# DLRM tower: embedding lookup, pairwise dot products and a three-layer MLP

A Trainium2 kernel in raw Bass, and a series of changes to it. Each change is traced through the code, then its result is given.

The kernel works on pairs of 128-sample tiles. Twelve 1000-row tables sit in SBUF as a high and a low part and are looked up by one-hot matmuls, with the vector engine building the one-hots from id rows; the other twenty features are gathered by indirect DMA and transposed on the tensor engine in chunks of four. The scalar engine moves both kinds into `rows_T`, the tensor engine forms each sample's 32 by 32 Gram matrix in `gram_ps`, and the vector engine turns it into `pairs` together with the dense features. The three layers of one pair are interleaved with the lookups of the next, and the two banks of `work_ps` hold chunks, transposed pairs and layer results in turn. Counting semaphores order all of it, with many thresholds from `at(i, o, per_pair, more)`, and the last pair is unrolled with its layers done tile by tile.

## The inputs

The reference program's inputs, by name, type and shape:

~~~text
dense_ctx: float32 [2048, 16]
ids: int32 [2048, 32]
tbl_0: float32 [1000, 128]
tbl_1: float32 [12500, 128]
tbl_2: float32 [1000, 128]
tbl_3: float32 [1000, 128]
tbl_4: float32 [1250, 128]
tbl_5: float32 [12500, 128]
tbl_6: float32 [125000, 128]
tbl_7: float32 [1000, 128]
tbl_8: float32 [1250, 128]
tbl_9: float32 [12500, 128]
tbl_10: float32 [1000, 128]
tbl_11: float32 [1000, 128]
tbl_12: float32 [1250, 128]
tbl_13: float32 [1000, 128]
tbl_14: float32 [12500, 128]
tbl_15: float32 [12500, 128]
tbl_16: float32 [1000, 128]
tbl_17: float32 [1000, 128]
tbl_18: float32 [12500, 128]
tbl_19: float32 [1000, 128]
tbl_20: float32 [1000, 128]
tbl_21: float32 [1000, 128]
tbl_22: float32 [1000, 128]
tbl_23: float32 [1000, 128]
tbl_24: float32 [1000, 128]
tbl_25: float32 [12500, 128]
tbl_26: float32 [12500, 128]
tbl_27: float32 [12500, 128]
tbl_28: float32 [1000, 128]
tbl_29: float32 [1000, 128]
tbl_30: float32 [1000, 128]
tbl_31: float32 [1000, 128]
W_top1: float32 [512, 512]
b_top1: float32 [512]
W_top2: float32 [512, 256]
b_top2: float32 [256]
W_top3: float32 [256, 1]
~~~

## The kernel

This version passes the check below.

~~~python
from contextlib import ExitStack
import concourse.bass as bass
from concourse import mybir
F32 = mybir.dt.float32
F32R = mybir.dt.float32r
I32 = mybir.dt.int32
ALU = mybir.AluOpType
ACT = mybir.ActivationFunctionType
P = 128
N_FEAT = 32
N_DENSE = 16
HALF = N_FEAT // 2
N_SEL = 12
SEL_ROWS = 1000
SEL_K = 8
SEL_P = SEL_ROWS // SEL_K
SEL_P16 = SEL_P // 16 * 16
K_HALF = SEL_K // 2
N_GATH = N_FEAT - N_SEL
CHUNK = 4
CHUNKS = [(c, min(CHUNK, N_GATH - c)) for c in range(0, N_GATH, CHUNK)]
NC = len(CHUNKS)
PAIR = 2 * P
Q = P // 4
UNITS = N_SEL // 2
UNIT_SLOTS = 2
HALF_SLOTS = 3
RAW_SLOTS = 4
def feature_slots(shapes):
    small = [f for f in range(N_FEAT) if shapes[f][0] == SEL_ROWS]
    selected = small[:N_SEL]
    return selected, [f for f in range(N_FEAT) if f not in selected]
def weight_rows(slots):
    def pair(a, b):
        i, j = sorted((slots[a], slots[b]))
        return i * N_FEAT - i * (i + 1) // 2 + j - i - 1
    n_pairs = N_FEAT * (N_FEAT - 1) // 2
    rows = []
    for g in range(HALF):
        for f in range(N_FEAT):
            h = f - HALF
            if f < HALF:
                rows.append(pair(f, g + HALF))
            elif h < g:
                rows.append(pair(f, g + HALF))
            elif h > g:
                rows.append(pair(g, h))
            else:
                rows.append(n_pairs + g)
    return rows
def dlrm_tower(nc, dense, ids, ids_selected, tables_selected, tables_gathered,
               w1, b1, w2, b2, w3, identity, row_numbers, upper_mask, out):
    n_samples = ids.shape[0]
    n_tiles = n_samples // P
    n_pairs = n_tiles // 2
    last = n_pairs - 1
    h1_n, h2_n = w2.shape
    K1, K2, K3 = w1.shape[0] // P, h1_n // P, h2_n // P
    assert n_pairs >= 3 and (K1, K2, K3) == (4, 4, 2) and NC == 5 and UNITS == 6 and n_pairs >= 4
    with ExitStack() as ctx:
        def sb(name, shape, dt=F32):
            return ctx.enter_context(nc.sbuf_tensor(name, shape, dt))
        def psum(name, shape, dt=F32):
            return ctx.enter_context(nc.psum_tensor(name, shape, dt))
        def sem(name):
            return ctx.enter_context(nc.semaphore(name))
        rows_T = sb("rows_T", [P, 2, P, N_FEAT])
        table_hi = sb("table_hi", [P, N_SEL, SEL_K, P], F32R)
        table_lo = sb("table_lo", [P, N_SEL, SEL_K, P], F32R)
        gathered = sb("gathered", [P, 2, N_GATH, P])
        onehot = sb("onehot", [P, HALF_SLOTS, K_HALF, 2, PAIR], F32R)
        id_rows = sb("id_rows", [P, UNIT_SLOTS, 2, PAIR], I32)
        tile_ids = sb("tile_ids", [P, n_tiles, N_GATH], I32)
        dense_sb = sb("dense_sb", [P, n_tiles, N_DENSE])
        ident = sb("ident", [P, P])
        row_no = sb("row_no", [P, SEL_K])
        mask = sb("mask", [P, HALF, HALF], I32)
        pairs = sb("pairs", [P, 2, N_FEAT, N_FEAT])
        w1_sb = sb("w1_sb", [P, K1, h1_n])
        w2_sb = sb("w2_sb", [P, K2, h2_n])
        vectors = sb("vectors", [P, K2 + 2 * K3])
        b1_sb, b2_sb, w3_sb = vectors[:, 0:K2], vectors[:, K2:K2 + K3], vectors[:, K2 + K3:]
        x0 = sb("x0", [P, K1, PAIR])
        x1 = sb("x1", [P, K2, PAIR])
        x2 = x0[:, 0:K3, :]
        y_sb = x1[:, 0, 0:2 * Q].rearrange("p (t s) -> p t s", t=2)
        raw_slots = [pairs[:, 0, :, :].rearrange("p g f -> p (g f)"),
                     pairs[:, 1, :, :].rearrange("p g f -> p (g f)"),
                     x0[:, :, :].rearrange("p k s -> p (k s)"),
                     x1[:, :, :].rearrange("p k s -> p (k s)")]
        def raw(f):
            return raw_slots[f % RAW_SLOTS]
        sel_ps = psum("sel_ps", [P, 2, 2, PAIR])
        gram_ps = psum("gram_ps", [P, 4 * 16 * N_FEAT])
        work_ps = psum("work_ps", [P, 2, CHUNK, P])
        chunk_bank = [0, 1, 1, 0, 0, 1, 0, 1, 0, 1]
        pairs_bank = [0, 1]
        def layer_ps(bank, n):
            return work_ps[:, bank, 2 * n:2 * n + 2, :].rearrange("p a s -> p (a s)")
        def doubles():
            return gram_ps[:, :].rearrange("p (s a g) -> p s a g", a=2, g=N_FEAT)
        def singles():
            return gram_ps[:, 0:P * N_FEAT // 4].rearrange("p (s g) -> p s g", g=N_FEAT)
        row_no_in = sem("row_no_in")
        ident_in = sem("ident_in")
        consts_in = sem("consts_in")
        weights_in = sem("weights_in")
        table_in = [sem(f"table_in{f}") for f in range(N_SEL)]
        id_row_in = [sem(f"id_row_in{s}") for s in range(UNIT_SLOTS)]
        first_ids_in = sem("first_ids_in")
        tile_ids_in = sem("tile_ids_in")
        chunk_in = [[sem(f"chunk_in{b}_{c}") for c in range(NC)] for b in range(2)]
        hi_ready = sem("hi_ready")
        table_ready = sem("table_ready")
        onehot_ready = sem("onehot_ready")
        onehot_used = sem("onehot_used")
        sel_moved = sem("sel_moved")
        chunk_turned = sem("chunk_turned")
        chunk_moved = sem("chunk_moved")
        gram_done = sem("gram_done")
        gram_read = sem("gram_read")
        pairs_merged = sem("pairs_merged")
        pairs_ready = sem("pairs_ready")
        x0_done = sem("x0_done")
        x0_ready = sem("x0_ready")
        x1_done = sem("x1_done")
        x1_ready = sem("x1_ready")
        x2_done = sem("x2_done")
        x2_ready = sem("x2_ready")
        y_done = sem("y_done")
        y_ready = sem("y_ready")
        out_stored = sem("out_stored")
        def at(i, o, per_pair, more=0):
            return i * per_pair + (o * per_pair + more)
        def out_rows(first):
            return out[:, bass.ds(first, PAIR)].rearrange("o (t q s) -> (o q) t s", t=2, q=4)
        def known_first(i, o):
            return isinstance(i, int) and i + o == 0
        block = ctx.enter_context(nc.Block())
        @block.sync
        def _(sp):
            def load_id_rows(i, o, u):
                slot = u % UNIT_SLOTS
                if u >= UNIT_SLOTS:
                    sp.wait_ge(onehot_ready, at(i, o, 2 * UNITS, 2 * (u - UNIT_SLOTS + 1)))
                elif not known_first(i, o):
                    sp.wait_ge(onehot_ready, at(i, o - 1, 2 * UNITS, 2 * (u + UNITS - UNIT_SLOTS + 1)))
                rows = ids_selected[2 * u:2 * u + 2, bass.ds(at(i, o, PAIR), PAIR)]
                sp.dma_start(id_rows[:, slot, :, :], rows.unsqueeze(0).broadcast_to([P, 2, PAIR])
                             ).then_inc(id_row_in[slot], 16)
            def load_table(f):
                if f >= RAW_SLOTS:
                    sp.wait_ge(table_ready, f - RAW_SLOTS + 1)
                sp.dma_start(raw(f)[0:SEL_P16, :], tables_selected[f, 0:SEL_P16, :]).then_inc(table_in[f], 16)
                sp.dma_start(raw(f)[SEL_P16:SEL_P, :], tables_selected[f, SEL_P16:SEL_P, :]
                             ).then_inc(table_in[f], 16)
            sp.dma_start(row_no[:, :], row_numbers).then_inc(row_no_in, 16)
            load_id_rows(0, 0, 0)
            load_table(0)
            load_table(1)
            load_id_rows(0, 0, 1)
            load_table(2)
            sp.dma_start(ident[:, :], identity).then_inc(ident_in, 16)
            load_table(3)
            for u in range(2, UNITS):
                load_table(2 * u)
                load_id_rows(0, 0, u)
                load_table(2 * u + 1)
            sp.dma_start(mask[:, :, :], upper_mask).then_inc(consts_in, 16)
            for q in range(4):
                sp.dma_start(dense_sb[32 * q:32 * q + 32, :, :],
                             dense.rearrange("(t s q) k -> q s t k", s=P // 4, q=4)[q]).then_inc(consts_in, 16)
            for src, dst in ((w1.rearrange("(k p) n -> p k n", p=P), w1_sb[:, :, :]),
                             (w2.rearrange("(k p) n -> p k n", p=P), w2_sb[:, :, :]),
                             (w3, w3_sb[:, :]), (b1, b1_sb[:, :]), (b2, b2_sb[:, :])):
                sp.dma_start(dst, src).then_inc(weights_in, 16)
            with sp.Fori(0, n_pairs - 1) as i:
                for u in range(UNITS):
                    load_id_rows(i, 1, u)
            sp.wait_ge(out_stored, n_pairs * 16)
        @block.gpsimd
        def _(pool):
            for p in range(n_pairs):
                for t in range(2):
                    if p == 0 and t == 0:
                        pool.wait_ge(first_ids_in, 16)
                    elif p == 0:
                        pool.wait_ge(tile_ids_in, 16)
                    for c, (first, n) in enumerate(CHUNKS):
                        if p > 0:
                            pool.wait_ge(chunk_turned, 2 * NC * (p - 1) + NC * t + c + 1)
                        pool.nop(nofuse=True)
                        for g in range(first, first + n):
                            slot_id = tile_ids[:, 2 * p + t, g:g + 1]
                            nc.gpsimd.indirect_dma_start(
                                gathered[:, t, g, :], None, tables_gathered[g],
                                bass.IndirectOffsetOnAxis(ap=slot_id, axis=0)).then_inc(chunk_in[t][c], 16)
        @block.tensor
        def _(pe):
            def turn(i, o, cc, bank=None):
                t, c = divmod(cc, NC)
                first, n = CHUNKS[c]
                pe.wait_ge(chunk_in[t][c], at(i, o, 16 * n, 16 * n))
                first_pair = known_first(i, o)
                if bank is not None:
                    pe.wait_ge(chunk_moved, at(i, o, 2 * NC, cc))
                elif cc == 1 and not first_pair:
                    pe.wait_ge(sel_moved, at(i, o, UNITS, 2))
                elif cc in (3, 5) and not first_pair:
                    pe.wait_ge(x0_ready, at(i, o - 1, 2, 1 if cc == 3 else 2))
                elif cc in (6, 7) and not first_pair:
                    pe.wait_ge(x1_ready, at(i, o - 1, 2, cc - 5))
                elif cc >= 2:
                    earlier = max(b for b in range(cc) if chunk_bank[b] == chunk_bank[cc])
                    pe.wait_ge(chunk_moved, at(i, o, 2 * NC, earlier + 1))
                for g in range(n):
                    last_op = nc.tensor.transpose(work_ps[:, chunk_bank[cc] if bank is None else bank, g, :], gathered[:, t, first + g, :],
                                                  ident[:, :])
                last_op.then_inc(chunk_turned, 1)
            def select(i, o, u):
                for h in range(2):
                    pe.wait_ge(onehot_ready, at(i, o, 2 * UNITS, 2 * u + h + 1))
                    if h == 0 and u >= 2:
                        pe.wait_ge(sel_moved, at(i, o, UNITS, u - 1))
                    elif h == 0 and not known_first(i, o):
                        pe.wait_ge(sel_moved, at(i, o - 1, UNITS, UNITS + u - 1))
                    for e in range(2):
                        for kk in range(K_HALF):
                            k = h * K_HALF + kk
                            for part in (table_hi, table_lo):
                                last_op = nc.tensor.matmul(sel_ps[:, u % 2, e, :], part[0:SEL_P, 2 * u + e, k, :],
                                                           onehot[0:SEL_P, (2 * u + h) % HALF_SLOTS, kk, e, :],
                                                           start=(e == 0 and k == 0 and part is table_hi),
                                                           stop=(e == 1 and k == SEL_K - 1 and part is table_lo))
                    last_op.then_inc(onehot_used, 1)
            def gram_waits(i, o, t):
                pe.wait_ge(chunk_moved, at(i, o, 2 * NC, NC * (t + 1)))
                pe.wait_ge(sel_moved, at(i, o, UNITS, UNITS))
                if not (known_first(i, o) and t == 0):
                    pe.wait_ge(gram_read, at(i, o, 2, t))
            def gram_doubles(t):
                for s in range(P // 4):
                    for j in range(2):
                        rows = rows_T[:, t, 4 * s + 2 * j:4 * s + 2 * j + 2, :].rearrange("p a g -> p (a g)")
                        last_op = nc.tensor.matmul(gram_ps[64 * j:64 * j + 64, 64 * s:64 * s + 64], rows, rows,
                                                   start=True, stop=True)
                last_op.then_inc(gram_done, 1)
            def gram_singles(t):
                for s in range(P // 4):
                    for j in range(4):
                        rows = rows_T[:, t, 4 * s + j, :]
                        last_op = nc.tensor.matmul(singles()[32 * j:32 * j + 32, s, :], rows, rows,
                                                   start=True, stop=True)
                last_op.then_inc(gram_done, 1)
            def turn_pairs(i, o, t, bank):
                pe.wait_ge(pairs_ready, at(i, o, 2, t + 1))
                for k in range(K1):
                    g = HALF + k * (P // N_FEAT)
                    last_op = nc.tensor.transpose(
                        work_ps[:, bank, k, :],
                        pairs[:, t, g:g + P // N_FEAT, :].rearrange("p g f -> p (g f)"), ident[:, :])
                last_op.then_inc(x0_done, 1)
            def layer3(i, o, bank=1):
                pe.wait_ge(x2_ready, at(i, o, 1, 1))
                for k in range(K3):
                    samples = x2[:, k, :].rearrange("p (t q s) -> p q t s", t=2, q=4)
                    for q in range(4):
                        last_op = nc.tensor.matmul(
                            work_ps[32 * q:32 * q + 32, bank, 0, 0:2 * Q].rearrange("p (t s) -> p t s", t=2),
                            w3_sb[:, k:k + 1].to_broadcast([P, 32]), samples[:, q, :, :],
                            start=(k == 0), stop=(k == K3 - 1))
                last_op.then_inc(y_done, 1)
            def layer1(i, o, m):
                for n in range(2):
                    for k in range(K1):
                        first = (2 * m + n) * P
                        last_op = nc.tensor.matmul(layer_ps(m, n), w1_sb[:, k, first:first + P],
                                                   x0[:, k, :], start=(k == 0), stop=(k == K1 - 1))
                last_op.then_inc(x1_done, 1)
            def layer2(i, o):
                pe.wait_ge(x1_ready, at(i, o, 2, 2))
                for n in range(K3):
                    for k in range(K2):
                        last_op = nc.tensor.matmul(layer_ps(0, n), w2_sb[:, k, n * P:(n + 1) * P],
                                                   x1[:, k, :], start=(k == 0), stop=(k == K2 - 1))
                last_op.then_inc(x2_done, 1)
            def to_first_gram(i, o):
                turn(i, o, 0)
                select(i, o, 2)
                turn(i, o, 1)
                pe.wait_ge(chunk_moved, at(i, o, 2 * NC, 1))
                turn_pairs(i, o - 1, 0, pairs_bank[0])
                select(i, o, 3)
                turn(i, o, 2)
                turn(i, o, 3)
                select(i, o, 4)
                pe.wait_ge(chunk_moved, at(i, o, 2 * NC, 3))
                turn_pairs(i, o - 1, 1, pairs_bank[1])
                turn(i, o, 4)
                select(i, o, 5)
                turn(i, o, 5)
                for m in range(2):
                    pe.wait_ge(chunk_moved, at(i, o, 2 * NC, 5 + m))
                    layer1(i, o - 1, m)
                gram_waits(i, o, 0)
                gram_doubles(0)
                turn(i, o, 6)
                turn(i, o, 7)
            for u in range(UNITS):
                pe.wait_ge(table_ready, 2 * u + 2)
                select(0, 0, u)
                if u == 1:
                    pe.wait_ge(ident_in, 16)
                for cc in ((), (0,), (1, 2), (3, 4), (5,), (6, 7))[u]:
                    turn(0, 0, cc)
            gram_waits(0, 0, 0)
            gram_doubles(0)
            select(0, 1, 0)
            turn(0, 0, 8)
            turn(0, 0, 9)
            select(0, 1, 1)
            gram_waits(0, 0, 1)
            gram_singles(1)
            pe.wait_ge(weights_in, 80)
            with pe.Fori(0, n_pairs - 2) as i:
                to_first_gram(i, 1)
                select(i, 2, 0)
                turn(i, 1, 8)
                turn(i, 1, 9)
                select(i, 2, 1)
                pe.wait_ge(chunk_moved, at(i, 1, 2 * NC, 9))
                layer2(i, 0)
                gram_waits(i, 1, 1)
                gram_singles(1)
                layer3(i, 0)
            def layer1_tile(t):
                pe.wait_ge(x0_ready, 2 * last + t + 1)
                for n in range(K2):
                    for k in range(K1):
                        last_op = nc.tensor.matmul(work_ps[:, 1 - t, n, :], w1_sb[:, k, n * P:(n + 1) * P],
                                                   x0[:, k, t * P:(t + 1) * P],
                                                   start=(k == 0), stop=(k == K1 - 1))
                last_op.then_inc(x1_done, 1)
            def layer2_tile(t):
                pe.wait_ge(x1_ready, 2 * last + t + 1)
                for n in range(K3):
                    for k in range(K2):
                        last_op = nc.tensor.matmul(work_ps[:, 1 - t, n, :], w2_sb[:, k, n * P:(n + 1) * P],
                                                   x1[:, k, t * P:(t + 1) * P],
                                                   start=(k == 0), stop=(k == K2 - 1))
                last_op.then_inc(x2_done, 1)
            def layer3_tile(t):
                pe.wait_ge(x2_ready, last + t + 1)
                for k in range(K3):
                    for q in range(4):
                        first = t * P + q * Q
                        last_op = nc.tensor.matmul(work_ps[32 * q:32 * q + 32, 1 - t, K3, 0:Q],
                                                   w3_sb[:, k:k + 1].to_broadcast([P, 32]),
                                                   x2[:, k, first:first + Q],
                                                   start=(k == 0), stop=(k == K3 - 1))
                last_op.then_inc(y_done, 1)
            to_first_gram(0, last)
            pe.wait_ge(chunk_moved, 2 * NC * last + 7)
            layer2(0, last - 1)
            turn(0, last, 8, 1)
            layer3(0, last - 1, 0)
            turn(0, last, 9, 1)
            pe.wait_ge(y_ready, last)
            turn_pairs(0, last, 0, 0)
            gram_waits(0, last, 1)
            gram_singles(1)
            layer1_tile(0)
            turn_pairs(0, last, 1, 0)
            layer1_tile(1)
            layer2_tile(0)
            layer2_tile(1)
            layer3_tile(0)
            layer3_tile(1)
        @block.scalar
        def _(act):
            def move_chunk(i, o, cc, bank=None):
                t, c = divmod(cc, NC)
                first, n = CHUNKS[c]
                act.wait_ge(chunk_turned, at(i, o, 2 * NC, cc + 1))
                nc.scalar.activation(
                    rows_T[:, t, :, N_SEL + first:N_SEL + first + n],
                    work_ps[:, chunk_bank[cc] if bank is None else bank, 0:n, :].rearrange("p f s -> p s f"), ACT.Copy).then_inc(chunk_moved, 1)
            def move_unit(i, o, u):
                if u == 0 and not known_first(i, o):
                    act.wait_ge(gram_done, at(i, o, 2))
                act.wait_ge(onehot_used, at(i, o, 2 * UNITS, 2 * u + 2))
                nc.scalar.activation(rows_T[:, :, :, 2 * u:2 * u + 2].rearrange("p t s e -> p (t s) e"),
                                     sel_ps[:, u % 2, :, :].rearrange("p e s -> p s e"), ACT.Copy
                                     ).then_inc(sel_moved, 1)
            def move_x0(i, o, t, bank):
                act.wait_ge(x0_done, at(i, o, 2, t + 1))
                nc.scalar.activation(
                    x0[:, :, t * P:(t + 1) * P].rearrange("p k (s q) -> p k q s", q=4),
                    work_ps[:, bank, :, :].rearrange("p k (q s) -> p k q s", q=4), ACT.Copy).then_inc(x0_ready, 1)
            def move_x1(i, o, m):
                act.wait_ge(x1_done, at(i, o, 2, m + 1))
                if m == 0 and not known_first(i, o):
                    act.wait_ge(out_stored, at(i, o, 16))
                for n in range(2 * m, 2 * m + 2):
                    last_op = nc.scalar.activation(x1[:, n, :], layer_ps(m, n % 2), ACT.Relu,
                                                   bias=b1_sb[:, n:n + 1])
                last_op.then_inc(x1_ready, 1)
            def move_x2(i, o):
                act.wait_ge(x2_done, at(i, o, 1, 1))
                for n in range(K3):
                    last_op = nc.scalar.activation(x2[:, n, :], layer_ps(0, n), ACT.Relu,
                                                   bias=b2_sb[:, n:n + 1])
                last_op.then_inc(x2_ready, 1)
            def move_y(i, o, bank=1):
                act.wait_ge(y_done, at(i, o, 1, 1))
                nc.scalar.activation(y_sb, work_ps[:, bank, 0, 0:2 * Q].rearrange("p (t s) -> p t s", t=2),
                                     ACT.Copy).then_inc(y_ready, 1)
                act.wait_ge(y_ready, at(i, o, 1, 1))
                act.dma_start(out_rows(at(i, o, PAIR)), y_sb[0:P:32, :, :]).then_inc(out_stored, 16)
            def to_first_gram(i, o):
                move_chunk(i, o, 0)
                move_unit(i, o, 2)
                move_chunk(i, o, 1)
                move_x0(i, o - 1, 0, pairs_bank[0])
                move_unit(i, o, 3)
                move_chunk(i, o, 2)
                move_chunk(i, o, 3)
                move_unit(i, o, 4)
                move_x0(i, o - 1, 1, pairs_bank[1])
                move_chunk(i, o, 4)
                move_unit(i, o, 5)
                move_chunk(i, o, 5)
                move_x1(i, o - 1, 0)
                move_x1(i, o - 1, 1)
            def step_and_next(i, o):
                to_first_gram(i, o)
                for cc in range(6, 2 * NC):
                    move_chunk(i, o, cc)
                move_x2(i, o - 1)
                move_unit(i, o + 1, 0)
                move_y(i, o - 1)
                move_unit(i, o + 1, 1)
            act.dma_start(tile_ids[:, 0, :], ids[0:P, :]).then_inc(first_ids_in, 16)
            act.dma_start(tile_ids[:, 1:, :], ids[P:, :].rearrange("(t p) g -> p t g", p=P)
                          ).then_inc(tile_ids_in, 16)
            def split_table(f):
                act.wait_ge(table_in[f], 32)
                nc.scalar.activation(table_hi[0:SEL_P, f, :, :].rearrange("p k d -> p (k d)"),
                                     raw(f)[0:SEL_P, :], ACT.Copy).then_inc(hi_ready, 1)
            split_table(0)
            split_table(1)
            for u in range(UNITS):
                if u + 1 < UNITS:
                    split_table(2 * u + 2)
                    split_table(2 * u + 3)
                move_unit(0, 0, u)
                for cc in ((), (0,), (1, 2), (3, 4), (5,), (6, 7))[u]:
                    move_chunk(0, 0, cc)
            move_chunk(0, 0, 8)
            move_chunk(0, 0, 9)
            move_unit(0, 1, 0)
            move_unit(0, 1, 1)
            act.wait_ge(weights_in, 80)
            step_and_next(0, 1)
            with act.Fori(0, n_pairs - 3) as i:
                step_and_next(i, 2)
            to_first_gram(0, last)
            move_chunk(0, last, 6)
            move_chunk(0, last, 7)
            move_x2(0, last - 1)
            move_chunk(0, last, 8, 1)
            move_y(0, last - 1, 0)
            move_chunk(0, last, 9, 1)
            def move_x1_tile(t):
                act.wait_ge(x1_done, 2 * last + t + 1)
                if t == 0:
                    act.wait_ge(out_stored, 16 * last)
                for n in range(K2):
                    last_op = nc.scalar.activation(x1[:, n, t * P:(t + 1) * P], work_ps[:, 1 - t, n, :],
                                                   ACT.Relu, bias=b1_sb[:, n:n + 1])
                last_op.then_inc(x1_ready, 1)
            def move_x2_tile(t):
                act.wait_ge(x2_done, last + t + 1)
                for n in range(K3):
                    last_op = nc.scalar.activation(x2[:, n, t * P:(t + 1) * P], work_ps[:, 1 - t, n, :],
                                                   ACT.Relu, bias=b2_sb[:, n:n + 1])
                last_op.then_inc(x2_ready, 1)
            def move_y_tile(t):
                act.wait_ge(y_done, last + t + 1)
                nc.scalar.activation(y_sb[:, t, :], work_ps[:, 1 - t, K3, 0:Q], ACT.Copy).then_inc(y_ready, 1)
            move_x0(0, last, 0, 0)
            move_x0(0, last, 1, 0)
            move_x1_tile(0)
            move_x1_tile(1)
            move_x2_tile(0)
            move_x2_tile(1)
            move_y_tile(0)
            move_y_tile(1)
            act.wait_ge(y_ready, last + 2)
            act.dma_start(out_rows(last * PAIR), y_sb[0:P:32, :, :]).then_inc(out_stored, 16)
        @block.vector
        def _(dve):
            def compare(i, o, u, halves=(0, 1)):
                slot = u % UNIT_SLOTS
                dve.wait_ge(id_row_in[slot], at(i, o, 16 * UNITS // UNIT_SLOTS, 16 * (u // UNIT_SLOTS + 1)))
                for h in halves:
                    if not (known_first(i, o) and 2 * u + h < HALF_SLOTS):
                        dve.wait_ge(onehot_used, at(i, o, 2 * UNITS, 2 * u + h - HALF_SLOTS + 1))
                    for kk in range(K_HALF):
                        k = h * K_HALF + kk
                        for e in range(2):
                            last_op = nc.vector.tensor_scalar(onehot[:, (2 * u + h) % HALF_SLOTS, kk, e, :],
                                                              id_rows[:, slot, e, :], row_no[:, k:k + 1], None,
                                                              ALU.is_equal)
                    last_op.then_inc(onehot_ready, 1)
            def turn_doubles(i, o, q):
                if q == 0:
                    dve.wait_ge(gram_done, at(i, o, 2, 1))
                quadrant = slice(32 * q, 32 * q + 32)
                last_op = nc.vector.transpose(pairs[quadrant, 0, :, :],
                                              doubles()[quadrant, :, q % 2, :].rearrange("p s g -> p g s"))
                if q == 3:
                    last_op.then_inc(gram_read, 1)
            def turn_singles(i, o):
                dve.wait_ge(gram_done, at(i, o, 2, 2))
                nc.vector.transpose(pairs[:, 1, :, :], singles().rearrange("p s g -> p g s")
                                    ).then_inc(gram_read, 1)
            def merge_pairs(i, o, t):
                dve.wait_ge(gram_read, at(i, o, 2, t + 1))
                dve.nop(nofuse=True)
                nc.vector.copy_predicated(pairs[:, t, HALF:, HALF:], mask[:, :, :], pairs[:, t, 0:HALF, 0:HALF]
                                          ).then_inc(pairs_merged, 1)
                dve.wait_ge(pairs_merged, at(i, o, 2, t + 1))
                diagonal = pairs[:, t, HALF:, :].rearrange("p g f -> p (g f)")[:, HALF::N_FEAT + 1]
                nc.vector.tensor_copy(diagonal, dense_sb[:, bass.ds(at(i, o, 2, t), 1), :].rearrange(
                    "p t k -> p (t k)")).then_inc(pairs_ready, 1)
            def split_table(f):
                dve.wait_ge(hi_ready, f + 1)
                nc.vector.tensor_tensor(table_lo[0:SEL_P, f, :, :].rearrange("p k d -> p (k d)"),
                                        raw(f)[0:SEL_P, :],
                                        table_hi[0:SEL_P, f, :, :].rearrange("p k d -> p (k d)").bitcast(F32),
                                        ALU.subtract).then_inc(table_ready, 1)
            def to_first_gram(i, o):
                turn_singles(i, o - 1)
                compare(i, o, 3, (1,))
                merge_pairs(i, o - 1, 1)
                compare(i, o, 4)
                compare(i, o, 5)
            def gram0_and_next(i, o):
                compare(i, o + 1, 0)
                compare(i, o + 1, 1, (0,))
                for q in range(4):
                    turn_doubles(i, o, q)
                compare(i, o + 1, 1, (1,))
                merge_pairs(i, o, 0)
                compare(i, o + 1, 2)
                compare(i, o + 1, 3, (0,))
            dve.wait_ge(row_no_in, 16)
            compare(0, 0, 0)
            split_table(0)
            split_table(1)
            compare(0, 0, 1, (0,))
            split_table(2)
            compare(0, 0, 1, (1,))
            split_table(3)
            for u in range(2, UNITS):
                compare(0, 0, u, (0,))
                split_table(2 * u)
                split_table(2 * u + 1)
                compare(0, 0, u, (1,))
            dve.wait_ge(consts_in, 80)
            gram0_and_next(0, 0)
            with dve.Fori(0, n_pairs - 2) as i:
                to_first_gram(i, 1)
                gram0_and_next(i, 1)
            to_first_gram(0, last)
            for q in range(4):
                turn_doubles(0, last, q)
            merge_pairs(0, last, 0)
            turn_singles(0, last)
            merge_pairs(0, last, 1)
def kernel(**inputs):
    import numpy as np
    import concourse.bacc as bacc
    from concourse.bass_utils import run_bass_kernel_spmd
    tables = [np.asarray(inputs[f"tbl_{f}"]) for f in range(N_FEAT)]
    selected, gathered = feature_slots([t.shape for t in tables])
    ids = np.asarray(inputs["ids"])
    arrays = {
        "dense": np.asarray(inputs["dense_ctx"]),
        "ids": ids[:, gathered],
        "ids_selected": ids[:, selected].T,
        "tables_selected": np.stack([tables[f].reshape(SEL_P, SEL_K * P) for f in selected]),
        **{f"table_{f}": tables[f] for f in gathered},
        "w1": np.asarray(inputs["W_top1"])[weight_rows(selected + gathered)],
        "b1": np.asarray(inputs["b_top1"]).reshape(-1, P).T,
        "w2": np.asarray(inputs["W_top2"]),
        "b2": np.asarray(inputs["b_top2"]).reshape(-1, P).T,
        "w3": np.asarray(inputs["W_top3"]).reshape(-1, P).T,
        "identity": np.eye(P, dtype=np.float32),
        "row_numbers": np.arange(P * SEL_K, dtype=np.float32).reshape(P, SEL_K),
        "upper_mask": np.tile(np.triu(np.ones((HALF, HALF), np.int32), 1), (P, 1, 1)),
    }
    arrays = {name: np.ascontiguousarray(a) for name, a in arrays.items()}
    nc = bacc.Bacc("TRN2", target_bir_lowering=False, num_devices=1)
    dram = {name: nc.dram_tensor(name, a.shape, mybir.dt.from_np(a.dtype), kind="ExternalInput").ap()
            for name, a in arrays.items()}
    n_samples = ids.shape[0]
    out = nc.dram_tensor("out", (1, n_samples), F32, kind="ExternalOutput").ap()
    dlrm_tower(nc, dram["dense"], dram["ids"], dram["ids_selected"], dram["tables_selected"],
               [dram[f"table_{f}"] for f in gathered], dram["w1"], dram["b1"], dram["w2"], dram["b2"],
               dram["w3"], dram["identity"], dram["row_numbers"], dram["upper_mask"], out)
    result = run_bass_kernel_spmd(nc, [arrays], core_ids=[0])
    return result.results[0]["out"].reshape(n_samples, 1)
~~~

## The check

Each version is built for the chip and then run in the instruction-level simulator with its race detector on. The run must end, and the outputs must be finite and agree with the reference within bounds. A version can fail by a data race (a PSUM bank conflict among them), a semaphore race, a deadlock, NaN or inf, wrong values, a read of memory that it has not written, or a refusal by the build. The simulator fills memory that was never written with NaN and refuses most reads of bytes that still belong to an earlier tile.

## Change 1, to the kernel above

~~~diff
--- before.py
+++ after.py
@@ -305,7 +305,6 @@
                 gram_waits(i, o, 0)
                 gram_doubles(0)
                 turn(i, o, 6)
-                turn(i, o, 7)
             for u in range(UNITS):
                 pe.wait_ge(table_ready, 2 * u + 2)
                 select(0, 0, u)
@@ -324,6 +323,7 @@
             pe.wait_ge(weights_in, 80)
             with pe.Fori(0, n_pairs - 2) as i:
                 to_first_gram(i, 1)
+                turn(i, 1, 7)
                 select(i, 2, 0)
                 turn(i, 1, 8)
                 turn(i, 1, 9)
@@ -362,19 +362,21 @@
             to_first_gram(0, last)
             pe.wait_ge(chunk_moved, 2 * NC * last + 7)
             layer2(0, last - 1)
-            turn(0, last, 8, 1)
+            turn(0, last, 7)
             layer3(0, last - 1, 0)
-            turn(0, last, 9, 1)
+            pe.wait_ge(chunk_moved, 2 * NC * last + 8)
+            turn_pairs(0, last, 0, 1)
+            layer1_tile(0)
             pe.wait_ge(y_ready, last)
-            turn_pairs(0, last, 0, 0)
+            turn(0, last, 8, 0)
+            turn(0, last, 9, 0)
             gram_waits(0, last, 1)
             gram_singles(1)
-            layer1_tile(0)
+            layer2_tile(0)
+            layer3_tile(0)
             turn_pairs(0, last, 1, 0)
             layer1_tile(1)
-            layer2_tile(0)
             layer2_tile(1)
-            layer3_tile(0)
             layer3_tile(1)
         @block.scalar
         def _(act):
@@ -466,11 +468,9 @@
                 step_and_next(i, 2)
             to_first_gram(0, last)
             move_chunk(0, last, 6)
+            move_x2(0, last - 1)
             move_chunk(0, last, 7)
-            move_x2(0, last - 1)
-            move_chunk(0, last, 8, 1)
             move_y(0, last - 1, 0)
-            move_chunk(0, last, 9, 1)
             def move_x1_tile(t):
                 act.wait_ge(x1_done, 2 * last + t + 1)
                 if t == 0:
@@ -488,13 +488,15 @@
             def move_y_tile(t):
                 act.wait_ge(y_done, last + t + 1)
                 nc.scalar.activation(y_sb[:, t, :], work_ps[:, 1 - t, K3, 0:Q], ACT.Copy).then_inc(y_ready, 1)
-            move_x0(0, last, 0, 0)
+            move_x0(0, last, 0, 1)
+            move_x1_tile(0)
+            move_chunk(0, last, 8, 0)
+            move_chunk(0, last, 9, 0)
+            move_x2_tile(0)
+            move_y_tile(0)
             move_x0(0, last, 1, 0)
-            move_x1_tile(0)
             move_x1_tile(1)
-            move_x2_tile(0)
             move_x2_tile(1)
-            move_y_tile(0)
             move_y_tile(1)
             act.wait_ge(y_ready, last + 2)
             act.dma_start(out_rows(last * PAIR), y_sb[0:P:32, :, :]).then_inc(out_stored, 16)
~~~

The change issues `turn(…, 7)` after `to_first_gram` and reorders the last pair's tail, so that the first tile's top layers run around chunks 8 and 9, with new `work_ps` banks. Two things are to be checked: whether every `work_ps` bank in the tail is read out before the tensor engine writes it again, and whether the scalar engine's moves follow the order and banks of the tensor engine's writes.

Bank 0 receives chunk 6, then `layer2` behind `pe.wait_ge(chunk_moved, 2 * NC * last + 7)`. `layer3(0, last - 1, 0)` waits for `x2_ready` at `last`, chunk 8 follows `pe.wait_ge(y_ready, last)`, chunk 9 waits for `chunk_moved` 10·last + 9, and `turn_pairs(0, last, 1, 0)` stands behind `gram_waits(0, last, 1)`, which asks for 10·last + 10. In bank 1, chunk 7 waits for `x1_ready` 2·last, `turn_pairs(0, last, 0, 1)` for `chunk_moved` 10·last + 8, and tile 0's layers for `x0_ready`, `x1_ready` and `x2_ready`, as tile 1's layers do in bank 0. Each count is posted by the scalar move that read the previous content, so nothing unread is overwritten.

The tensor engine writes chunk 6, layer 2, chunk 7, layer 3, tile 0's pairs and layer 1, chunks 8 and 9, tile 0's layers 2 and 3, then tile 1's four results. The scalar engine calls `move_chunk` 6, `move_x2`, `move_chunk` 7, `move_y`, `move_x0(0, last, 0, 1)`, `move_x1_tile(0)`, and so on in that sequence, with banks 0, 0, 1, 0, 1, 1, 0, 0, 1, 1, then 0 on both sides. No move waits for a write that depends on a later move.

Verdict: it passes the check.

Result: the version passed the check.

## Change 2, to the kernel above

~~~diff
--- before.py
+++ after.py
@@ -99,8 +99,8 @@
             return work_ps[:, bank, 2 * n:2 * n + 2, :].rearrange("p a s -> p (a s)")
         def doubles():
             return gram_ps[:, :].rearrange("p (s a g) -> p s a g", a=2, g=N_FEAT)
-        def singles():
-            return gram_ps[:, 0:P * N_FEAT // 4].rearrange("p (s g) -> p s g", g=N_FEAT)
+        def singles(t):
+            return gram_ps[:, t * P * N_FEAT // 4:(t + 1) * P * N_FEAT // 4].rearrange("p (s g) -> p s g", g=N_FEAT)
         row_no_in = sem("row_no_in")
         ident_in = sem("ident_in")
         consts_in = sem("consts_in")
@@ -164,8 +164,8 @@
             load_table(3)
             for u in range(2, UNITS):
                 load_table(2 * u)
+                load_table(2 * u + 1)
                 load_id_rows(0, 0, u)
-                load_table(2 * u + 1)
             sp.dma_start(mask[:, :, :], upper_mask).then_inc(consts_in, 16)
             for q in range(4):
                 sp.dma_start(dense_sb[32 * q:32 * q + 32, :, :],
@@ -238,18 +238,18 @@
                 pe.wait_ge(sel_moved, at(i, o, UNITS, UNITS))
                 if not (known_first(i, o) and t == 0):
                     pe.wait_ge(gram_read, at(i, o, 2, t))
-            def gram_doubles(t):
-                for s in range(P // 4):
+            def gram_part(t, first, n):
+                for s in range(first, first + n):
                     for j in range(2):
                         rows = rows_T[:, t, 4 * s + 2 * j:4 * s + 2 * j + 2, :].rearrange("p a g -> p (a g)")
                         last_op = nc.tensor.matmul(gram_ps[64 * j:64 * j + 64, 64 * s:64 * s + 64], rows, rows,
                                                    start=True, stop=True)
-                last_op.then_inc(gram_done, 1)
+                return last_op
             def gram_singles(t):
                 for s in range(P // 4):
                     for j in range(4):
                         rows = rows_T[:, t, 4 * s + j, :]
-                        last_op = nc.tensor.matmul(singles()[32 * j:32 * j + 32, s, :], rows, rows,
+                        last_op = nc.tensor.matmul(singles(t)[32 * j:32 * j + 32, s, :], rows, rows,
                                                    start=True, stop=True)
                 last_op.then_inc(gram_done, 1)
             def turn_pairs(i, o, t, bank):
@@ -303,7 +303,7 @@
                     pe.wait_ge(chunk_moved, at(i, o, 2 * NC, 5 + m))
                     layer1(i, o - 1, m)
                 gram_waits(i, o, 0)
-                gram_doubles(0)
+                gram_part(0, 0, 32).then_inc(gram_done, 1)
                 turn(i, o, 6)
                 turn(i, o, 7)
             for u in range(UNITS):
@@ -314,13 +314,13 @@
                 for cc in ((), (0,), (1, 2), (3, 4), (5,), (6, 7))[u]:
                     turn(0, 0, cc)
             gram_waits(0, 0, 0)
-            gram_doubles(0)
+            gram_part(0, 0, P // 4).then_inc(gram_done, 1)
             select(0, 1, 0)
             turn(0, 0, 8)
             turn(0, 0, 9)
             select(0, 1, 1)
             gram_waits(0, 0, 1)
-            gram_singles(1)
+            gram_part(1, 0, P // 4).then_inc(gram_done, 1)
             pe.wait_ge(weights_in, 80)
             with pe.Fori(0, n_pairs - 2) as i:
                 to_first_gram(i, 1)
@@ -331,7 +331,7 @@
                 pe.wait_ge(chunk_moved, at(i, 1, 2 * NC, 9))
                 layer2(i, 0)
                 gram_waits(i, 1, 1)
-                gram_singles(1)
+                gram_part(1, 0, 32).then_inc(gram_done, 1)
                 layer3(i, 0)
             def layer1_tile(t):
                 pe.wait_ge(x0_ready, 2 * last + t + 1)
@@ -513,17 +513,17 @@
                                                               id_rows[:, slot, e, :], row_no[:, k:k + 1], None,
                                                               ALU.is_equal)
                     last_op.then_inc(onehot_ready, 1)
-            def turn_doubles(i, o, q):
+            def turn_gram(i, o, t, q):
                 if q == 0:
-                    dve.wait_ge(gram_done, at(i, o, 2, 1))
+                    dve.wait_ge(gram_done, at(i, o, 2, t + 1))
                 quadrant = slice(32 * q, 32 * q + 32)
-                last_op = nc.vector.transpose(pairs[quadrant, 0, :, :],
+                last_op = nc.vector.transpose(pairs[quadrant, t, :, :],
                                               doubles()[quadrant, :, q % 2, :].rearrange("p s g -> p g s"))
                 if q == 3:
                     last_op.then_inc(gram_read, 1)
-            def turn_singles(i, o):
-                dve.wait_ge(gram_done, at(i, o, 2, 2))
-                nc.vector.transpose(pairs[:, 1, :, :], singles().rearrange("p s g -> p g s")
+            def turn_gram_singles(i, o, t):
+                dve.wait_ge(gram_done, at(i, o, 2, t + 1))
+                nc.vector.transpose(pairs[:, t, :, :], singles(t).rearrange("p s g -> p g s")
                                     ).then_inc(gram_read, 1)
             def merge_pairs(i, o, t):
                 dve.wait_ge(gram_read, at(i, o, 2, t + 1))
@@ -541,7 +541,8 @@
                                         table_hi[0:SEL_P, f, :, :].rearrange("p k d -> p (k d)").bitcast(F32),
                                         ALU.subtract).then_inc(table_ready, 1)
             def to_first_gram(i, o):
-                turn_singles(i, o - 1)
+                for q in range(4):
+                    turn_gram(i, o - 1, 1, q)
                 compare(i, o, 3, (1,))
                 merge_pairs(i, o - 1, 1)
                 compare(i, o, 4)
@@ -550,7 +551,7 @@
                 compare(i, o + 1, 0)
                 compare(i, o + 1, 1, (0,))
                 for q in range(4):
-                    turn_doubles(i, o, q)
+                    turn_gram(i, o, 0, q)
                 compare(i, o + 1, 1, (1,))
                 merge_pairs(i, o, 0)
                 compare(i, o + 1, 2)
@@ -559,15 +560,10 @@
             compare(0, 0, 0)
             split_table(0)
             split_table(1)
-            compare(0, 0, 1, (0,))
-            split_table(2)
-            compare(0, 0, 1, (1,))
-            split_table(3)
-            for u in range(2, UNITS):
-                compare(0, 0, u, (0,))
+            for u in range(1, UNITS):
                 split_table(2 * u)
                 split_table(2 * u + 1)
-                compare(0, 0, u, (1,))
+                compare(0, 0, u)
             dve.wait_ge(consts_in, 80)
             gram0_and_next(0, 0)
             with dve.Fori(0, n_pairs - 2) as i:
@@ -575,9 +571,9 @@
                 gram0_and_next(i, 1)
             to_first_gram(0, last)
             for q in range(4):
-                turn_doubles(0, last, q)
+                turn_gram(0, last, 0, q)
             merge_pairs(0, last, 0)
-            turn_singles(0, last)
+            turn_gram_singles(0, last, 1)
             merge_pairs(0, last, 1)
 def kernel(**inputs):
     import numpy as np
~~~

The change computes both tiles' Gram products with `gram_part`, keeps `gram_singles` for the last pair's second tile, and reorders the table and id loads, splits and compares at startup. Two things are to be checked: whether each `turn_gram` or `turn_gram_singles` reads the `gram_ps` layout written for that tile, and whether the startup waits on `table_ready`, `hi_ready`, `onehot_ready` and `onehot_used` form no cycle.

`gram_part` multiplies samples 4s + 2j and 4s + 2j + 1 into partitions from 64j and columns from 64s. Sample 4s + q therefore lies in quadrant q, column block q % 2, which is `doubles()[quadrant, :, q % 2, :]` in `turn_gram` for either tile. For the last tile, `gram_singles(1)` writes `singles(1)`, columns 1024 to 2047, and `turn_gram_singles(0, last, 1)` reads that view. Each tile adds one to `gram_done` and one to `gram_read`; in pair p, `gram_waits` asks for `gram_read` 2p + t, so no product lands on an unread tile.

At startup, from u = 1, the vector engine's step u does splits 2u and 2u + 1, then compare u. The splits need `hi_ready` 2u + 2 from the scalar engine's step u − 1, behind unit u − 2's move. From u = 2, their loads need `table_ready` up to 2u − 2 and the id load needs `onehot_ready` 2u − 2, both from steps up to u − 2. The compare needs `onehot_used` up to 2u − 1, unit u − 1's first half, whose tables and one-hots come from step u − 1. Every wait points to an earlier step, so no cycle forms.

Verdict: it passes the check.

Result: the version passed the check.

## Change 3, on top of change 1

~~~diff
--- before.py
+++ after.py
@@ -130,6 +130,9 @@
         y_done = sem("y_done")
         y_ready = sem("y_ready")
         out_stored = sem("out_stored")
+        x0_half_ready = sem("x0_half_ready")
+        x1_half_ready = sem("x1_half_ready")
+        x2_half_ready = sem("x2_half_ready")
         def at(i, o, per_pair, more=0):
             return i * per_pair + (o * per_pair + more)
         def out_rows(first):
@@ -170,13 +173,17 @@
             for q in range(4):
                 sp.dma_start(dense_sb[32 * q:32 * q + 32, :, :],
                              dense.rearrange("(t s q) k -> q s t k", s=P // 4, q=4)[q]).then_inc(consts_in, 16)
+            load_id_rows(0, 1, 0)
+            load_id_rows(0, 1, 1)
             for src, dst in ((w1.rearrange("(k p) n -> p k n", p=P), w1_sb[:, :, :]),
                              (w2.rearrange("(k p) n -> p k n", p=P), w2_sb[:, :, :]),
                              (w3, w3_sb[:, :]), (b1, b1_sb[:, :]), (b2, b2_sb[:, :])):
                 sp.dma_start(dst, src).then_inc(weights_in, 16)
-            with sp.Fori(0, n_pairs - 1) as i:
+            for u in range(2, UNITS):
+                load_id_rows(0, 1, u)
+            with sp.Fori(0, n_pairs - 2) as i:
                 for u in range(UNITS):
-                    load_id_rows(i, 1, u)
+                    load_id_rows(i, 2, u)
             sp.wait_ge(out_stored, n_pairs * 16)
         @block.gpsimd
         def _(pool):
@@ -335,6 +342,8 @@
                 layer3(i, 0)
             def layer1_tile(t):
                 pe.wait_ge(x0_ready, 2 * last + t + 1)
+                if t == 1:
+                    pe.wait_ge(x0_half_ready, 1)
                 for n in range(K2):
                     for k in range(K1):
                         last_op = nc.tensor.matmul(work_ps[:, 1 - t, n, :], w1_sb[:, k, n * P:(n + 1) * P],
@@ -343,6 +352,8 @@
                 last_op.then_inc(x1_done, 1)
             def layer2_tile(t):
                 pe.wait_ge(x1_ready, 2 * last + t + 1)
+                if t == 1:
+                    pe.wait_ge(x1_half_ready, 1)
                 for n in range(K3):
                     for k in range(K2):
                         last_op = nc.tensor.matmul(work_ps[:, 1 - t, n, :], w2_sb[:, k, n * P:(n + 1) * P],
@@ -351,6 +362,8 @@
                 last_op.then_inc(x2_done, 1)
             def layer3_tile(t):
                 pe.wait_ge(x2_ready, last + t + 1)
+                if t == 1:
+                    pe.wait_ge(x2_half_ready, 1)
                 for k in range(K3):
                     for q in range(4):
                         first = t * P + q * Q
@@ -471,17 +484,23 @@
             move_x2(0, last - 1)
             move_chunk(0, last, 7)
             move_y(0, last - 1, 0)
+            def move_x0_half():
+                act.wait_ge(x0_done, 2 * last + 2)
+                nc.scalar.activation(
+                    x0[:, 0:K1 // 2, P:].rearrange("p k (s q) -> p k q s", q=4),
+                    work_ps[:, 0, 0:K1 // 2, :].rearrange("p k (q s) -> p k q s", q=4), ACT.Copy
+                    ).then_inc(x0_ready, 1)
             def move_x1_tile(t):
                 act.wait_ge(x1_done, 2 * last + t + 1)
                 if t == 0:
                     act.wait_ge(out_stored, 16 * last)
-                for n in range(K2):
+                for n in range(K2 if t == 0 else K2 // 2):
                     last_op = nc.scalar.activation(x1[:, n, t * P:(t + 1) * P], work_ps[:, 1 - t, n, :],
                                                    ACT.Relu, bias=b1_sb[:, n:n + 1])
                 last_op.then_inc(x1_ready, 1)
             def move_x2_tile(t):
                 act.wait_ge(x2_done, last + t + 1)
-                for n in range(K3):
+                for n in range(K3 if t == 0 else K3 // 2):
                     last_op = nc.scalar.activation(x2[:, n, t * P:(t + 1) * P], work_ps[:, 1 - t, n, :],
                                                    ACT.Relu, bias=b2_sb[:, n:n + 1])
                 last_op.then_inc(x2_ready, 1)
@@ -494,7 +513,7 @@
             move_chunk(0, last, 9, 0)
             move_x2_tile(0)
             move_y_tile(0)
-            move_x0(0, last, 1, 0)
+            move_x0_half()
             move_x1_tile(1)
             move_x2_tile(1)
             move_y_tile(1)
@@ -552,8 +571,11 @@
                 compare(i, o + 1, 0)
                 compare(i, o + 1, 1, (0,))
                 for q in range(4):
+                    if q == 2 and known_first(i, o):
+                        compare(i, o + 1, 1, (1,))
                     turn_doubles(i, o, q)
-                compare(i, o + 1, 1, (1,))
+                if not known_first(i, o):
+                    compare(i, o + 1, 1, (1,))
                 merge_pairs(i, o, 0)
                 compare(i, o + 1, 2)
                 compare(i, o + 1, 3, (0,))
@@ -581,6 +603,20 @@
             merge_pairs(0, last, 0)
             turn_singles(0, last)
             merge_pairs(0, last, 1)
+            dve.wait_ge(x0_done, 2 * last + 2)
+            nc.vector.tensor_copy(x0[:, K1 // 2:, P:].rearrange("p k (s q) -> p k q s", q=4),
+                                  work_ps[:, 0, K1 // 2:, :].rearrange("p k (q s) -> p k q s", q=4)
+                                  ).then_inc(x0_half_ready, 1)
+            dve.wait_ge(x1_done, 2 * last + 2)
+            for n in range(K2 // 2, K2):
+                last_op = nc.vector.tensor_scalar(x1[:, n, P:], work_ps[:, 0, n, :], b1_sb[:, n:n + 1], 0.0,
+                                                  ALU.add, ALU.max)
+            last_op.then_inc(x1_half_ready, 1)
+            dve.wait_ge(x2_done, last + 2)
+            for n in range(K3 // 2, K3):
+                last_op = nc.vector.tensor_scalar(x2[:, n, P:], work_ps[:, 0, n, :], b2_sb[:, n:n + 1], 0.0,
+                                                  ALU.add, ALU.max)
+            last_op.then_inc(x2_half_ready, 1)
 def kernel(**inputs):
     import numpy as np
     import concourse.bacc as bacc
~~~

The change shares the last tile's `x0`, `x1` and `x2` moves between the scalar and vector engines, prefetches id rows, and hoists one early `compare`. Two things are to be checked: whether the shared reads of `work_ps` bank 0 are safe and both halves finish before the tensor engine depends on them, and whether the hoisted `compare` waits only on `onehot_used` and `id_row_in` counts that can arrive.

`work_ps` is `[P, 2, CHUNK, P]` in fp32, and 4 · 128 · 4 = 2048 bytes, so `work_ps[:, 0, :, :]` is exactly one bank. `move_x0_half` reads `work_ps[:, 0, 0:K1 // 2, :]` on the scalar engine and the new `tensor_copy` reads `work_ps[:, 0, K1 // 2:, :]` on the vector engine, both on 128 partitions. Both wait for `x0_done` 2·last + 2, posted by `turn_pairs(0, last, 1, 0)`, and neither waits for the other. The Trainium skill, on the page "PSUM — Partial Sum Buffer", forbids two engines in one bank and quadrant at once, reads against reads and disjoint columns included; colliding reads mostly return wrong data on the chip.

`layer1_tile(1)` does wait for `x0_ready` and `x0_half_ready`, which orders the next write but not the two reads. The `x1` and `x2` halves share bank 0 likewise, after that wait.

The hoisted `compare` needs `onehot_used` 13, from the first half of `select(0, 1, 0)`, which waits for no `gram_read`. It needs `id_row_in[1]` 64, from `load_id_rows(0, 1, 1)`, which waits for `onehot_ready` 12. Both arrive; the unordered reads of one bank decide.

Verdict: it fails with a data race.

Result: the version failed with a data race.

~~~text
PsumBankConflict: PSUM bank conflict (core 0): Activation READ(work_ps) and the earlier DVE READ(work_ps) both use PSUM bank 6, partitions 0-31, and nothing orders them: the earlier instruction is DVE instruction #853 and engine Activation is only synchronized with DVE instructions through #852. Two engines may not access one 2048-byte PSUM bank within the same 32-partition quadrant at the same time, reads included and whether or not their bytes overlap (here partitions 0-127 on DVE and 0-127 on Activation): the bank is one single-ported RAM per partition and the hardware does not arbitrate. On trn2 the NEFF runs to completion and NRT reports TRAINIUM_NC_ERROR_TYPE_PSUM_COLLISION (NRT_EXEC_COMPLETED_WITH_ERR, code 1004), a colliding read can return corrupted data and a colliding Activation or DVE write is mostly dropped; measured for every pairing of a PE write, an Activation read or write and a DVE read or write in one block, clean across quadrants and across banks. Order the two with a semaphore wait, or put them on different banks. (neuron-cc's scheduler fences such pairs, in a pass concourse does not run; Tile serializes the accesses to each PSUM bank.)
[cut]
~~~

## Change 4, on top of change 2

~~~diff
--- before.py
+++ after.py
@@ -21,7 +21,6 @@
 CHUNKS = [(c, min(CHUNK, N_GATH - c)) for c in range(0, N_GATH, CHUNK)]
 NC = len(CHUNKS)
 PAIR = 2 * P
-Q = P // 4
 UNITS = N_SEL // 2
 UNIT_SLOTS = 2
 HALF_SLOTS = 3
@@ -83,7 +82,7 @@
         x0 = sb("x0", [P, K1, PAIR])
         x1 = sb("x1", [P, K2, PAIR])
         x2 = x0[:, 0:K3, :]
-        y_sb = x1[:, 0, 0:2 * Q].rearrange("p (t s) -> p t s", t=2)
+        y_sb = x1[0:1, 0, :]
         raw_slots = [pairs[:, 0, :, :].rearrange("p g f -> p (g f)"),
                      pairs[:, 1, :, :].rearrange("p g f -> p (g f)"),
                      x0[:, :, :].rearrange("p k s -> p (k s)"),
@@ -263,12 +262,8 @@
             def layer3(i, o, bank=1):
                 pe.wait_ge(x2_ready, at(i, o, 1, 1))
                 for k in range(K3):
-                    samples = x2[:, k, :].rearrange("p (t q s) -> p q t s", t=2, q=4)
-                    for q in range(4):
-                        last_op = nc.tensor.matmul(
-                            work_ps[32 * q:32 * q + 32, bank, 0, 0:2 * Q].rearrange("p (t s) -> p t s", t=2),
-                            w3_sb[:, k:k + 1].to_broadcast([P, 32]), samples[:, q, :, :],
-                            start=(k == 0), stop=(k == K3 - 1))
+                    last_op = nc.tensor.matmul(layer_ps(bank, 0)[0:1, :], w3_sb[:, k:k + 1], x2[:, k, :],
+                                               start=(k == 0), stop=(k == K3 - 1))
                 last_op.then_inc(y_done, 1)
             def layer1(i, o, m):
                 for n in range(2):
@@ -352,12 +347,9 @@
             def layer3_tile(t):
                 pe.wait_ge(x2_ready, last + t + 1)
                 for k in range(K3):
-                    for q in range(4):
-                        first = t * P + q * Q
-                        last_op = nc.tensor.matmul(work_ps[32 * q:32 * q + 32, 1 - t, K3, 0:Q],
-                                                   w3_sb[:, k:k + 1].to_broadcast([P, 32]),
-                                                   x2[:, k, first:first + Q],
-                                                   start=(k == 0), stop=(k == K3 - 1))
+                    last_op = nc.tensor.matmul(work_ps[0:1, 1 - t, K3, :], w3_sb[:, k:k + 1],
+                                               x2[:, k, t * P:(t + 1) * P],
+                                               start=(k == 0), stop=(k == K3 - 1))
                 last_op.then_inc(y_done, 1)
             to_first_gram(0, last)
             pe.wait_ge(chunk_moved, 2 * NC * last + 7)
@@ -413,10 +405,9 @@
                 last_op.then_inc(x2_ready, 1)
             def move_y(i, o, bank=1):
                 act.wait_ge(y_done, at(i, o, 1, 1))
-                nc.scalar.activation(y_sb, work_ps[:, bank, 0, 0:2 * Q].rearrange("p (t s) -> p t s", t=2),
-                                     ACT.Copy).then_inc(y_ready, 1)
+                nc.scalar.activation(y_sb[:, :], layer_ps(bank, 0)[0:1, :], ACT.Copy).then_inc(y_ready, 1)
                 act.wait_ge(y_ready, at(i, o, 1, 1))
-                act.dma_start(out_rows(at(i, o, PAIR)), y_sb[0:P:32, :, :]).then_inc(out_stored, 16)
+                act.dma_start(out[:, bass.ds(at(i, o, PAIR), PAIR)], y_sb[:, :]).then_inc(out_stored, 16)
             def to_first_gram(i, o):
                 move_chunk(i, o, 0)
                 move_unit(i, o, 2)
@@ -487,7 +478,8 @@
                 last_op.then_inc(x2_ready, 1)
             def move_y_tile(t):
                 act.wait_ge(y_done, last + t + 1)
-                nc.scalar.activation(y_sb[:, t, :], work_ps[:, 1 - t, K3, 0:Q], ACT.Copy).then_inc(y_ready, 1)
+                nc.scalar.activation(y_sb[:, t * P:(t + 1) * P], work_ps[0:1, 1 - t, K3, :], ACT.Copy
+                                     ).then_inc(y_ready, 1)
             move_x0(0, last, 0, 0)
             move_x0(0, last, 1, 0)
             move_x1_tile(0)
@@ -497,7 +489,7 @@
             move_y_tile(0)
             move_y_tile(1)
             act.wait_ge(y_ready, last + 2)
-            act.dma_start(out_rows(last * PAIR), y_sb[0:P:32, :, :]).then_inc(out_stored, 16)
+            act.dma_start(out[:, last * PAIR:n_samples], y_sb[:, :]).then_inc(out_stored, 16)
         @block.vector
         def _(dve):
             def compare(i, o, u, halves=(0, 1)):
~~~

The change has layer 3 write one output row instead of four partition groups, makes `y_sb` a 256-column row of `x1`, stores it contiguously and removes `Q`. Two things are to be checked: whether the shapes and sample order agree from `layer3` and `layer3_tile` through `y_sb` to `out`, and whether the wider `y_sb` overwrites nothing in `x1` that is still to be read.

`layer3` multiplies `w3_sb[:, k:k + 1]`, one column, by `x2[:, k, :]`, 256 columns, into `layer_ps(bank, 0)[0:1, :]`. That is 1 by 256, as are `y_sb[:, :]` and the slice of `out`. `layer3_tile` writes 1 by 128 into `work_ps[0:1, 1 - t, K3, :]`, and `move_y_tile` reads it into columns from `t * P`. Partition 32q + s of `pairs` holds sample 4s + q, and the `(s q)` rearrangement in `move_x0` puts that sample in column 4s + q. The layers keep columns, so the contiguous store is in sample order.

The row of `x1` behind `y_sb` holds layer 1 results for layer 2. `move_x2` waits for `x2_done`, posted by the last matmul of `layer2`, before `move_y` writes the row. The next pair's `move_x1` first waits for `out_stored`, 16 per earlier pair. In the tail, `move_x2_tile(1)` waits for `x2_done` `last + 2`, after both calls of `layer2_tile`, and stands ahead of both `move_y_tile` calls; `move_x1_tile(0)` waits for `16 * last`. No unread value is overwritten.

Verdict: it passes the check.

Result: the version passed the check.

## Change 5, on top of change 1

~~~diff
--- before.py
+++ after.py
@@ -26,6 +26,7 @@
 UNIT_SLOTS = 2
 HALF_SLOTS = 3
 RAW_SLOTS = 4
+SPLIT_K = 2
 def feature_slots(shapes):
     small = [f for f in range(N_FEAT) if shapes[f][0] == SEL_ROWS]
     selected = small[:N_SEL]
@@ -170,13 +171,17 @@
             for q in range(4):
                 sp.dma_start(dense_sb[32 * q:32 * q + 32, :, :],
                              dense.rearrange("(t s q) k -> q s t k", s=P // 4, q=4)[q]).then_inc(consts_in, 16)
+            load_id_rows(0, 1, 0)
+            load_id_rows(0, 1, 1)
             for src, dst in ((w1.rearrange("(k p) n -> p k n", p=P), w1_sb[:, :, :]),
                              (w2.rearrange("(k p) n -> p k n", p=P), w2_sb[:, :, :]),
                              (w3, w3_sb[:, :]), (b1, b1_sb[:, :]), (b2, b2_sb[:, :])):
                 sp.dma_start(dst, src).then_inc(weights_in, 16)
-            with sp.Fori(0, n_pairs - 1) as i:
+            for u in range(2, UNITS):
+                load_id_rows(0, 1, u)
+            with sp.Fori(0, n_pairs - 2) as i:
                 for u in range(UNITS):
-                    load_id_rows(i, 1, u)
+                    load_id_rows(i, 2, u)
             sp.wait_ge(out_stored, n_pairs * 16)
         @block.gpsimd
         def _(pool):
@@ -245,13 +250,14 @@
                         last_op = nc.tensor.matmul(gram_ps[64 * j:64 * j + 64, 64 * s:64 * s + 64], rows, rows,
                                                    start=True, stop=True)
                 last_op.then_inc(gram_done, 1)
-            def gram_singles(t):
-                for s in range(P // 4):
+            def gram_singles(t, half):
+                for s in range(half * P // 8, (half + 1) * P // 8):
                     for j in range(4):
                         rows = rows_T[:, t, 4 * s + j, :]
                         last_op = nc.tensor.matmul(singles()[32 * j:32 * j + 32, s, :], rows, rows,
                                                    start=True, stop=True)
-                last_op.then_inc(gram_done, 1)
+                if half == 1:
+                    last_op.then_inc(gram_done, 1)
             def turn_pairs(i, o, t, bank):
                 pe.wait_ge(pairs_ready, at(i, o, 2, t + 1))
                 for k in range(K1):
@@ -319,7 +325,8 @@
             turn(0, 0, 9)
             select(0, 1, 1)
             gram_waits(0, 0, 1)
-            gram_singles(1)
+            gram_singles(1, 0)
+            gram_singles(1, 1)
             pe.wait_ge(weights_in, 80)
             with pe.Fori(0, n_pairs - 2) as i:
                 to_first_gram(i, 1)
@@ -328,10 +335,10 @@
                 turn(i, 1, 8)
                 turn(i, 1, 9)
                 select(i, 2, 1)
-                pe.wait_ge(chunk_moved, at(i, 1, 2 * NC, 9))
+                gram_waits(i, 1, 1)
+                gram_singles(1, 0)
                 layer2(i, 0)
-                gram_waits(i, 1, 1)
-                gram_singles(1)
+                gram_singles(1, 1)
                 layer3(i, 0)
             def layer1_tile(t):
                 pe.wait_ge(x0_ready, 2 * last + t + 1)
@@ -371,8 +378,9 @@
             turn(0, last, 8, 0)
             turn(0, last, 9, 0)
             gram_waits(0, last, 1)
-            gram_singles(1)
+            gram_singles(1, 0)
             layer2_tile(0)
+            gram_singles(1, 1)
             layer3_tile(0)
             turn_pairs(0, last, 1, 0)
             layer1_tile(1)
@@ -538,10 +546,14 @@
                     "p t k -> p (t k)")).then_inc(pairs_ready, 1)
             def split_table(f):
                 dve.wait_ge(hi_ready, f + 1)
-                nc.vector.tensor_tensor(table_lo[0:SEL_P, f, :, :].rearrange("p k d -> p (k d)"),
-                                        raw(f)[0:SEL_P, :],
-                                        table_hi[0:SEL_P, f, :, :].rearrange("p k d -> p (k d)").bitcast(F32),
-                                        ALU.subtract).then_inc(table_ready, 1)
+                raw_f = raw(f).rearrange("p (k d) -> p k d", d=P)
+                for k in range(0, SEL_K, SPLIT_K):
+                    last_op = nc.vector.tensor_tensor(
+                        table_lo[0:SEL_P, f, k:k + SPLIT_K, :].rearrange("p k d -> p (k d)"),
+                        raw_f[0:SEL_P, k:k + SPLIT_K, :].rearrange("p k d -> p (k d)"),
+                        table_hi[0:SEL_P, f, k:k + SPLIT_K, :].rearrange("p k d -> p (k d)").bitcast(F32),
+                        ALU.subtract)
+                last_op.then_inc(table_ready, 1)
             def to_first_gram(i, o):
                 turn_singles(i, o - 1)
                 compare(i, o, 3, (1,))
@@ -552,8 +564,11 @@
                 compare(i, o + 1, 0)
                 compare(i, o + 1, 1, (0,))
                 for q in range(4):
+                    if q == 2 and known_first(i, o):
+                        compare(i, o + 1, 1, (1,))
                     turn_doubles(i, o, q)
-                compare(i, o + 1, 1, (1,))
+                if not known_first(i, o):
+                    compare(i, o + 1, 1, (1,))
                 merge_pairs(i, o, 0)
                 compare(i, o + 1, 2)
                 compare(i, o + 1, 3, (0,))
~~~

The change issues `gram_singles` in halves around layer 2, cuts `split_table` into smaller subtractions, prefetches id rows and hoists one early `compare`. Two things are to be checked: whether `gram_waits`, now ahead of `layer2`, can be met and covers the reuse of `work_ps` bank 0, and whether the hoisted `compare` and `load_id_rows` wait only on `onehot_used`, `id_row_in` and `onehot_ready` counts that can arrive.

For pair p = i + 1, `gram_waits(i, 1, 1)` asks for `chunk_moved` 10p + 10, `sel_moved` 6p + 6 and `gram_read` 2p + 1. `step_and_next` moves chunks 6 to 9 ahead of `move_x2`, and unit 5 inside `to_first_gram`. `turn_doubles` needs `gram_done` 2p + 1, and the compares ahead of it need `onehot_used` up to 12p + 12, all issued before. Nothing here needs layer 2. Bank 0 last held chunk 8, whose move is within 10p + 10, so `layer2` may write it. Matmuls complete in program order (the Trainium skill, "PSUM — Partial Sum Buffer"), so the increment on the second half covers both halves.

The hoisted `compare` needs `onehot_used` 13, from the first half of `select(0, 1, 0)`, which waits for no `gram_read`, and `id_row_in[1]` 64. The fourth load into slot 1, `load_id_rows(0, 1, 1)`, waits for `onehot_ready` 12, which pair 0's compares reach. Units 2 to 5 wait for 14, 16, 18 and 20, reached by pair 1's compares 0 to 3, whose ids are loaded earlier. The loop's `n_pairs - 2` trips load each remaining pair once.

Verdict: it passes the check.

Result: the version passed the check.
